# A change to a kernel

A Trainium2 kernel in Tile. Each change is traced through the code before it is run; then its result is given, and at the end why.

## The inputs

From the reference program:

~~~python
kernel_name = 'mk_recurrent_d1_jaxref_r4_19e06c'
def setup_inputs(seed: int=0):
    np.random.seed(seed)
    _w = jnp.asarray
    def _L0_attn_setup():
        import jax, jax.numpy as jnp
        import numpy as np
        EMBED_DIM = 256
        NUM_HEADS = 16
        CONTEXT = 250
        MAX_PERIOD = 10000.0
        HEAD_DIM = EMBED_DIM // NUM_HEADS
        def _apply_rope(q, k):
            B, H, T, D = q.shape
            ds = jnp.arange(D // 2, dtype=jnp.float32)
            freqs = jnp.exp(ds * (-np.log(MAX_PERIOD) * 2.0 / D))
            ts = jnp.arange(T, dtype=jnp.float32)
            ang = ts[:, None] * freqs[None, :]
            cos = jnp.cos(ang)
            sin = jnp.sin(ang)
            def rot(x):
                xr = x.reshape(B, H, T, D // 2, 2)
                xa, xb = (xr[..., 0], xr[..., 1])
                ya = xa * cos - xb * sin
                yb = xa * sin + xb * cos
                return jnp.stack([ya, yb], axis=-1).reshape(B, H, T, D)
            return (rot(q), rot(k))
        key = jax.random.key(seed)
        k1, k2, k3 = jax.random.split(key, 3)
        B, T = (2, 512)
        query = jax.random.normal(k1, (B, T, EMBED_DIM), jnp.float32)
        in_proj_w = jax.random.normal(k2, (3 * EMBED_DIM, EMBED_DIM), jnp.float32) * EMBED_DIM ** (-0.5)
        out_proj_w = jax.random.normal(k3, (EMBED_DIM, EMBED_DIM), jnp.float32) * EMBED_DIM ** (-0.5)
        return {'query': query, 'in_proj_w': in_proj_w, 'out_proj_w': out_proj_w}
    _L0_attn_in = _L0_attn_setup()
    def _L0_ffn_setup():
        import jax, jax.numpy as jnp
        import numpy as np
        import math
        D_IN = 256
        FEATURES = (1024, 1024, 256)
        BATCH, SEQ = (8, 512)
        def _conn_dense(kernel_bool, x):
            w = jnp.where(kernel_bool, jnp.float32(1.0), jnp.float32(-1.0))
            return x @ w
        key = jax.random.key(seed)
        kx, kk0, kk1, kk2 = jax.random.split(key, 4)
        x = jax.random.normal(kx, (BATCH, SEQ, D_IN), dtype=jnp.float32)
        k0 = jax.random.randint(kk0, (2 * D_IN, FEATURES[0]), 0, 2).astype(jnp.bool_)
        k1 = jax.random.randint(kk1, (FEATURES[0], FEATURES[1]), 0, 2).astype(jnp.bool_)
        k2 = jax.random.randint(kk2, (FEATURES[1], FEATURES[2]), 0, 2).astype(jnp.bool_)
        s0 = jnp.asarray(1.0 / math.sqrt(2 * D_IN), dtype=jnp.float32)
        s1 = jnp.asarray(1.0 / math.sqrt(FEATURES[0]), dtype=jnp.float32)
        s2 = jnp.asarray(1.0 / math.sqrt(FEATURES[1]), dtype=jnp.float32)
        return {'x': x, 'k0': k0, 'k1': k1, 'k2': k2, 's0': s0, 's1': s1, 's2': s2}
    _L0_ffn_in = _L0_ffn_setup()
    _d = {'L0_attn_query': _L0_attn_in['query'], 'L0_attn_in_proj_w': _L0_attn_in['in_proj_w'], 'L0_attn_out_proj_w': _L0_attn_in['out_proj_w'], 'L0_ffn_k0': _L0_ffn_in['k0'], 'L0_ffn_k1': _L0_ffn_in['k1'], 'L0_ffn_k2': _L0_ffn_in['k2'], 'L0_ffn_s0': _L0_ffn_in['s0'], 'L0_ffn_s1': _L0_ffn_in['s1'], 'L0_ffn_s2': _L0_ffn_in['s2']}
    _x0 = _d['L0_attn_query']
    _d['L0_attn_query'] = jax.random.normal(jax.random.fold_in(jax.random.key(seed), 1), (8, 512, 256), dtype=_x0.dtype)
    del _x0
    return _d
~~~

## The kernel

This version passes the check below. Parts that the changes do not touch are left out, as marked.

~~~python
import heapq
import itertools
from contextlib import ExitStack
import concourse.bass as bass
import concourse.tile as tile
from concourse import mybir
from concourse.bass import ds, ts
from concourse.masks import make_identity
from concourse._compat import with_exitstack
F32 = mybir.dt.float32
F32R = mybir.dt.float32r
F16 = mybir.dt.float16
U8 = mybir.dt.uint8
AF = mybir.ActivationFunctionType
ALU = mybir.AluOpType
HEADS = 16
CONTEXT = 250
MAX_PERIOD = 10000.0
EPS = 1e-5
MASKED = -1e30
LEAST, MOST = 1e-20, 1e30
LEAST_VAR = 1e-11
# ... lines 23 to 37 left out
):
    nc = tc.nc
    P = 128
    B, T, E = x.shape
    H = HEADS
    D = E // H
    NT = T // P
    EC = E // P
    F0, F1 = k0.shape[1], k1.shape[1]
    NF0, NF1 = F0 // P, F1 // P
    SEEN = (CONTEXT + P) // 2 * 2
    WIN = 3 * P
    NG = H // 4
    assert CONTEXT <= 2 * P and D == 16 and EC == 2 and NT == 4 and NG == 4
    const = ctx.enter_context(tc.tile_pool(name="const", bufs=1))
    xpool = ctx.enter_context(tc.tile_pool(name="xpool", bufs=1))
    one = ctx.enter_context(tc.tile_pool(name="one", bufs=1))
    stacks = ctx.enter_context(tc.tile_pool(name="stacks", bufs=2))
    turned = ctx.enter_context(tc.tile_pool(name="turned", bufs=1))
    work = ctx.enter_context(tc.tile_pool(name="work", bufs=2))
    small = ctx.enter_context(tc.tile_pool(name="small", bufs=4))
    hpool = ctx.enter_context(tc.tile_pool(name="hpool", bufs=1))
    probs = ctx.enter_context(tc.tile_pool(name="probs", bufs=2))
    dram = ctx.enter_context(tc.tile_pool(name="dram", bufs=2, space=bass.MemoryType.DRAM))
    PSUM = bass.MemoryType.PSUM
    ps_s = ctx.enter_context(tc.tile_pool(name="ps_s", bufs=2, space=PSUM))
    ps_o = ctx.enter_context(tc.tile_pool(name="ps_o", bufs=1, space=PSUM))
    ps_m = ctx.enter_context(tc.tile_pool(name="ps_m", bufs=3, space=PSUM))
    xs = {}
    def load_x(b, t):
        xs[b, t] = xpool.tile([P, E], F32, tag=f"x{t}", name=f"x_{b}_{t}")
        queue = nc.scalar if b == 0 and t >= NT // 2 else nc.sync
        queue.dma_start(xs[b, t], x[b, ts(t, P), :])
    raw = ctx.enter_context(ExitStack())
    raw_pool = raw.enter_context(tc.tile_pool(name="raw", bufs=1))
    s_sb = const.tile([P, 5], F32, name="s_sb")
    first_half, second_half = s_sb[:, 3:4], s_sb[:, 4:5]
    wqkv_sb = const.tile([P, EC, 3 * E], F32, name="wqkv_sb")
    wo_sb = const.tile([P, EC, E], F32, name="wo_sb")
    rope_sb = const.tile([P, 2, T], F32, name="rope_sb")
    kb0 = raw_pool.tile([P, 2 * EC, F0], U8, name="kb0")
    kb1 = raw_pool.tile([P, NF0, F1], U8, name="kb1")
    kb2 = raw_pool.tile([P, NF1, E], U8, name="kb2")
    for t in range(NT):
        load_x(0, t)
    nc.scalar.dma_start(s_sb, s)
    for n in (1, 0, 2):
        nc.scalar.dma_start(
            wqkv_sb[:, :, ts(n, E)], w_qkv[:, ts(n, E)].rearrange("(c p) f -> p c f", p=P)
        )
    nc.sync.dma_start(kb0, k0.rearrange("(c p) f -> p c f", p=P))
    nc.sync.dma_start(rope_sb, rope.rearrange("i p t -> p i t"))
    nc.scalar.dma_start(kb1, k1.rearrange("(c p) f -> p c f", p=P))
    nc.sync.dma_start(kb2, k2.rearrange("(c p) f -> p c f", p=P))
    nc.sync.dma_start(wo_sb, w_o.rearrange("(c p) f -> p c f", p=P))
    ident = const.tile([P, P], F32, name="ident")
    make_identity(nc, ident)
    ones = const.tile([P, NT], F32, name="ones")
    nc.gpsimd.memset(ones, 1.0)
    minus_half = const.tile([P, NT], F32, name="minus_half")
    nc.gpsimd.memset(minus_half, -0.5)
    v_pad = const.tile([P, NT, H // 2, 3, D], F32, name="v_pad")
    nc.gpsimd.memset(v_pad, 1.0)
    counts = const.tile([P, 3 * B], F32, name="counts")
    w0, w1, w2 = (
        {
            p: const.tile(shape, dt, name=f"w{i}{p}_sb")
            for p, dt in (("h", F16), ("l", F32R))
        }
        for i, shape in enumerate(([P, EC, F0], [P, NF0, F1], [P, NF1, E]))
    )
    sgn = const.tile([P, 3], F32, name="sgn")
    sgnx = const.tile([P, 1], F32, name="sgnx")
    sgn2 = const.tile([P, 3], F32, name="sgn2")
    sgnn = const.tile([P, 3], F32, name="sgnn")
    scales = const.tile([P, 2], F32, name="scales")
    def signs():
        nc.vector.tensor_scalar(sgn2, s_sb[:, 0:3], 0.0, None, ALU.is_gt)
        nc.vector.tensor_scalar(sgnn, s_sb[:, 0:3], 0.0, None, ALU.is_lt)
        nc.vector.tensor_tensor(sgn, sgn2, sgnn, ALU.subtract)
        nc.vector.tensor_scalar(sgnx, sgn[:, 0:1], X_SCALE, None, ALU.mult)
        nc.vector.tensor_scalar(sgn2, sgn, 2.0 * W1_SCALE, None, ALU.mult)
        nc.vector.tensor_scalar(sgnn, sgn, -W1_SCALE, None, ALU.mult)
    def make_w0h(c):
        nc.vector.tensor_tensor(w0["h"][:, c], kb0[:, c], kb0[:, EC + c], ALU.subtract)
    def make_w0l(c):
        nc.scalar.copy(w0["l"][:, c], w0["h"][:, c])
    def make_w1(f, p, engine):
        w, k = w1[p][:, :, ts(f, P)], kb1[:, :, ts(f, P)]
        if engine is nc.scalar:
            nc.scalar.activation(w, k, AF.Identity, bias=sgnn[:, 1:2], scale=sgn2[:, 1:2])
        else:
            engine.tensor_scalar(w, k, sgn2[:, 1:2], sgnn[:, 1:2], ALU.mult, ALU.add)
    def make_w2():
        for p in "hl":
            nc.gpsimd.tensor_scalar(w2[p], kb2, 2.0, -1.0, ALU.mult, ALU.add)
        mag = small.tile([P, 3], F32, tag="mag", name="mag")
        nc.vector.tensor_tensor(mag, s_sb[:, 0:3], sgn, ALU.mult)
        nc.vector.tensor_scalar(
            mag[:, 0:1], mag[:, 0:1], 8.0 / (X_SCALE * W1_SCALE), mag[:, 1:2],
            ALU.mult, ALU.mult,
        )
        nc.vector.tensor_tensor(scales[:, 0:1], mag[:, 0:1], s_sb[:, 2:3], ALU.mult)
        nc.vector.tensor_scalar(scales[:, 1:2], scales[:, 0:1], -1.0, None, ALU.mult)
    SEQ = 42.0
    L1, L2, L3 = 0.87, 3.45, 1.87
    states = {}
    quick = set()
    def warm(count_):
        pw = ps_o.tile([P, P], F32, tag="po", name="warm")
        for n in range(count_):
            nc.tensor.matmul(pw, ident, ident, start=(n == 0), stop=(n == count_ - 1))
    def run(pieces):
        clock, count_, due = 0.0, itertools.count(), []
        def follow(at, more):
            for delay, f in more if isinstance(more, list) else ():
                heapq.heappush(due, (at + delay, next(count_), f))
        for _, cost, f in sorted(pieces, key=lambda piece: piece[0]):
            while due and due[0][0] <= clock:
                at, _, g = heapq.heappop(due)
                follow(at, g())
# ... lines 159 to 161 left out
        while due:
            at, _, g = heapq.heappop(due)
            follow(at, g())
    def stats(b):
        st = states[b] = {}
        n = 2 if b == 0 else NT
        mv = small.tile([P, NT, 2], F32, tag="mv", name=f"mv_{b}")
        rstd = small.tile([P, NT], F32, tag="rstd", name=f"rstd_{b}")
        st["mv"], st["rstd"] = mv, rstd
        for t in range(NT):
            bn = small.tile([P, 6], F32, tag="bn", name=f"bn_{b}_{t}")
            nc.vector.bn_stats(bn, xs[b, t])
            nc.vector.bn_aggr(mv[:, t, :], bn)
            if (t + 1) % n == 0:
                part = rstd[:, t + 1 - n : t + 1]
                nc.vector.tensor_scalar(part, mv[:, t + 1 - n : t + 1, 1], EPS, None, ALU.add)
                nc.gpsimd.tensor_tensor(part, part, minus_half[:, :n], ALU.pow)
        if b > 0:
            enough(b)
    def enough(b):
        mv = states[b]["mv"]
        nc.vector.scalar_tensor_tensor(
            mv[:, :, 1], mv[:, :, 1], LEAST_VAR, ones, ALU.is_ge, ALU.mult,
            accum_out=counts[:, 2 * B + b : 2 * B + b + 1],
        )
    def norm(b, t):
        st = states[b]
        xn = st["xn", t] = work.tile([P, E], F32, tag="xn", name=f"xn_{b}_{t}")
        nc.vector.tensor_scalar(
            xn, xs[b, t], st["mv"][:, t, 0:1], st["rstd"][:, t : t + 1],
            ALU.subtract, ALU.mult,
        )
    def turn_x(b, t, plain=False):
        st = states[b]
        xn = st.pop(("xn", t))
        if t == 0:
            st["xT"] = one.tile([P, EC, T], F32, tag="xT", name=f"xT_{b}")
            if plain:
                st["xp"] = one.tile([P, EC, T], F32, tag="xl", name=f"xp_{b}")
            else:
                for p, dt in (("h", F16), ("l", F32R)):
                    st["x" + p] = one.tile([P, EC, T], dt, tag="x" + p, name=f"x{p}_{b}")
        if b == 0 and not plain and t < 2:
            pt = ps_s.tile([P, 2, T], F32, tag="sc", name=f"xnT_ps_{b}_{t}")
            pt = pt[:, 0, : EC * P].rearrange("p (c q) -> p c q", c=EC)
        else:
            pt = ps_m.tile([P, EC, P], F32, tag="mm", name=f"xnT_ps_{b}_{t}")
        for c in range(EC):
            nc.tensor.transpose(pt[:, c, :], xn[:, ts(c, P)], ident)
        if plain:
            nc.vector.tensor_copy(st["xT"][:, :, ts(t, P)], pt)
            nc.scalar.mul(st["xp"][:, :, ts(t, P)], pt, sgnx)
            return
        hi, lo = (st["x" + p][:, :, ts(t, P)] for p in "hl")
        xT = st["xT"][:, :, ts(t, P)]
        def high():
            nc.scalar.mul(hi, pt, sgnx)
        def parts_():
            nc.vector.tensor_copy(xT, pt)
            high()
        def low():
            nc.vector.scalar_tensor_tensor(lo, pt, sgnx, hi, ALU.mult, ALU.subtract)
        if b == 0:
            nc.scalar.copy(xT, pt)
            st["parts", t] = [high, low]
            if t + 1 == NT:
                first_parts(2, 3)
            return
        return [(0.0, parts_), (0.5, low)]
    def first_parts(*tiles):
        for t in tiles:
            for f in states[0].pop(("parts", t)):
                f()
    def project_v(b, t):
        st = states[b]
        v = ps_m.tile([P, H // 2, 2, D], F32, tag="mm", name=f"v_ps_{b}_{t}")
        for c in range(EC):
            nc.tensor.matmul(
                v.rearrange("p n s d -> p (n s d)"),
                st["xT"][:, c, ts(t, P)],
                wqkv_sb[:, c, 2 * E :],
                start=(c == 0),
                stop=(c == EC - 1),
            )
        return [(0.0, lambda: nc.scalar.copy(v_pad[:, t, :, 0:3:2, :], v))]
    def project(b, what, part):
        st = states[b]
        col = E * "qk".index(what) + P * "ab".index(part)
        if b == 0 and what == "q":
            ps = ps_s.tile([P, 2, T], F32, tag="sc", name=f"{what}{part}_ps_{b}")[:, 0]
        else:
            ps = ps_m.tile([P, T], F32, tag="mm", name=f"{what}{part}_ps_{b}")
        for c in range(EC):
            nc.tensor.matmul(
                ps, wqkv_sb[:, c, ds(col, P)], st["xT"][:, c, :],
                start=(c == 0), stop=(c == EC - 1),
            )
        m = turned.tile(
            [P, 2, T], F32, tag=f"m{part}", name=f"m_{what}{part}_{b}",
            bufs=2 if part == "a" else 1,
        )
        st[what, part] = m
        hi_after, lo_after = (4.0, 5.1) if b else (7, 8.2) if what == "k" else (6, 7.2)
        def times(i):
            nc.vector.tensor_tensor(
                m[:, i], ps, rope_sb[:, i if part == "a" else 1 - i], ALU.mult
            )
        def both():
            times(0)
            times(1)
            if part == "b":
                return [
                    (1.4, lambda: rotate(b, what)),
                    (hi_after, lambda: split_hi(b, what)),
                    (lo_after, lambda: split_lo(b, what)),
                ]
        return [(1.5 if b == 0 and what + part == "qb" else 0.0, both)]
    def rotate(b, what):
        st = states[b]
        m, n = st[what, "a"], st.pop((what, "b"))
        for i, op in enumerate((ALU.subtract, ALU.add)):
            nc.gpsimd.tensor_tensor(m[:, i], m[:, i], n[:, i], op)
    def to_dram(b, what, part, tile_):
        st = states[b]
        for turn in range(2 if what == "q" else 1):
            if part == 0:
                st["dram", what, turn] = dram.tile(
                    [P, 4, T], F32, tag=f"{what}{turn}", name=f"d{what}{turn}_{b}"
                )
            nc.sync.dma_start(
                st["dram", what, turn][:, ds(2 * (part ^ turn), 2), :], tile_.bitcast(F32)
            )
    def split_hi(b, what):
        st = states[b]
        hi = st["hi"] = turned.tile([P, 2, T], F32R, tag="hi", name=f"{what}h_{b}")
        nc.scalar.copy(hi, st[what, "a"])
        to_dram(b, what, 0, hi)
    def split_lo(b, what):
        st = states[b]
        m = st.pop((what, "a"))
        lo = m.bitcast(F32R)
        nc.vector.tensor_tensor(lo, m, st["hi"].bitcast(F32), ALU.subtract)
        to_dram(b, what, 1, lo)
    def stack(b, g):
        st = states[b]
        for what in ("k0", "q0", "q1"):
            t = stacks.tile([P, T], F32R, tag=what, name=f"{what}_{b}_{g}")
            rows = st["dram", what[0], int(what[1])][32 * g : 32 * g + 32]
            nc.sync.dma_start(t.bitcast(F32), rows.rearrange("p n t -> (p n) t"))
            st[what, g] = t
    def prepare(b, plain=False):
        if b == 0:
            at = dict(stats=-40, norm=-38, x=-36, k=0, q=3, v=9.2)
            dx, dp, dv = 1.0, 1.5, 1.5
        else:
            at = dict(stats=9 if b > 1 else 12, norm=14.5, x=16.5, k=22, q=25, v=SEQ + 0.6)
            dx, dp, dv = 1.5, 1.5, 1.0
            at = {n: SEQ * (b - 1) + f for n, f in at.items()}
        out = [(at["stats"], 0, lambda: stats(b))]
        for t in range(NT):
            out += [
                (at["norm"] + dx * t, 0, lambda t=t: norm(b, t)),
                (at["x"] + dx * t, 0.25, lambda t=t: turn_x(b, t, plain)),
                (at["v"] + dv * t, 0.87, lambda t=t: project_v(b, t)),
            ]
        for what in "kq":
            out += [
                (at[what], 1.75, lambda w=what: project(b, w, "a")),
                (at[what] + dp, 1.75, lambda w=what: project(b, w, "b")),
            ]
        return out
    def layer(b, name, src, w, f, part=0, parts_=1, cols=slice(0, T)):
        st = states[b]
        nc_in = w["l"].shape[1]
        if f == 0 and part == 0 and cols.start == 0:
            for p, dt in (("h", F16), ("l", F32R)):
                st[name + p] = hpool.tile(
                    [P, NF0, T], dt, tag=f"{name}{p}", name=f"{name}{p}_{b}"
                )
        if part == 0:
            st["h"] = ps_m.tile([P, T], F32, tag="mm", name=f"h_ps_{b}_{f}")
        ph = st["h"][:, cols]
        of_both = [(p, c) for p in "hl" for c in range(nc_in)]
        n = len(of_both)
        for k in range(n * part // parts_, n * (part + 1) // parts_):
            p, c = of_both[k]
            nc.tensor.matmul(
                ph, w[p][:, c, ts(f, P)], st[src + p][:, c, cols],
                start=(k == 0), stop=(k == n - 1),
            )
        if part + 1 < parts_:
            return
        hi, lo = (st[name + p][:, f, cols] for p in "hl")
        def low():
            nc.vector.scalar_tensor_tensor(lo, ph, 0.0, hi, ALU.max, ALU.subtract)
        high = lambda: nc.scalar.activation(hi, ph, AF.Relu)
        return [(0.0, high), (0.6 if f + 1 < NF0 else 0.0, low)]
    def outputs(b):
        n = 1 if b + 1 < B else 2
        return [(f, ts(half, T // n)) for half in range(n) for f in range(EC)]
    def beside(b, u, tag):
        st = states[b]
        if b + 1 == B and u % 2:
            return st[tag][:, T // 2 :]
        if b + 1 == B and u == 2 and tag == "xr":
            st[tag] = turned.tile([P, 2, T], F32, tag="mb", name=f"xr_{b}_{u}", bufs=1)[:, 0]
        else:
            st[tag] = work.tile([P, T], F32, tag=tag, name=f"{tag}_{b}_{u}", bufs=1)
        return st[tag][:, : T // 2] if b + 1 == B else st[tag]
    def residual(b, u):
        f, cols = outputs(b)[u]
        xr = states[b]["xr", u] = beside(b, u, "xr")
        nc.sync.dma_start(xr, x_t[b, ts(f, P), cols])
    def last(b, u, how):
        st = states[b]
        f, cols = outputs(b)[u]
        if how == "final":
            pz = ps_s.tile([P, 2, T], F32, tag="sc", name=f"z_ps_{b}_{u}")[:, 0, : T // 2]
        else:
            pz = ps_m.tile([P, T], F32, tag="mm", name=f"z_ps_{b}_{u}")
            if b + 1 == B:
                pz = pz[:, : T // 2]
        if how == "at once":
            for c in range(NF1):
                nc.tensor.matmul(
                    pz, w2["l"][:, c, ts(f, P)].bitcast(F32), st["h2p"][:, c, cols],
                    start=(c == 0), stop=(c == NF1 - 1),
                )
# ... lines 390 to 396 left out
        if cols.start == 0:
            st["gate of", f] = outs.tile([P, T], F32, tag=f"gate{f}", name=f"gate_{b}_{f}")
# ... lines 399 to 402 left out
            def ends():
                nc.scalar.activation(den, pz, AF.Exp, scale=scales[:, 1:2])
                nc.scalar.activation(den, den, AF.Identity, bias=1.0)
                return [(0.0 if u == 2 else 0.88, ready)]
            def ready():
                nc.vector.reciprocal(den, den)
                nc.vector.scalar_tensor_tensor(
                    gate, pz, scales[:, 0:1], den, ALU.mult, ALU.mult
                )
            return [(0.0, ends)]
        def scale():
            nc.vector.tensor_scalar(gate, pz, scales[:, 0:1], None, ALU.mult)
            if how != "later":
                return [(7.5 if u == 0 else 11.0, lambda: gate_ready(b, u))]
        return [(0.0, scale)]
    def plain_ffn(b):
        st = states[b]
        for name, src, w in (("h1p", "xp", w0["l"]), ("h2p", "h1p", w1["l"])):
            h = st[name] = hpool.tile(
# ... lines 422 to 424 left out
            for f in range(NF0):
                ps = ps_m.tile([P, T], F32, tag="mm", name=f"f_h_{b}_{f}")
# ... lines 427 to 432 left out
    def gate_ready(b, u):
        st = states[b]
# ... lines 435 to 437 left out
        width = T // 2 if b + 1 == B else T
        def add():
            nc.gpsimd.tensor_scalar(den, den, 1.0, None, ALU.add)
            return [(0.9 + 1.1 * k, lambda k=k: invert_(k)) for k in range(2)]
        def invert_(k):
            part = den[:, ts(k, width // 2)]
            nc.vector.reciprocal(part, part)
            if k == 1:
                return [(1.8, lambda: nc.gpsimd.tensor_tensor(gate, gate, den, ALU.mult))]
        return [(0.5, add)]
    HALF = NF1 * L2 / 2 + 2 * L3
    def last_at(b, u):
        if b + 1 < B:
            return SEQ * (b + 1) + 4 * L1 * (u + 1) + 2 * L3 * u
        return SEQ * b + NF0 * L1 + NT * L3 + HALF * (u // 2 + 1) - 2 * L3 + L3 * (u % 2)
    def late(b, u):
        if b + 1 == B:
            return last_at(b, 3) + L3 + 0.9 * u
        return SEQ * (b + 1) + (33.5 + 6.4 * u if b + 2 < B else 19.2 + 5.0 * u)
    def finish_ffn(b, u, how):
        quick.add(last_at(b, u))
        out = [(last_at(b, u), L3 * (2 if b + 1 < B else 1), lambda: last(b, u, how))]
        if how == "later":
            out.append((late(b, u) - 4.5, 0, lambda: gate_ready(b, u)))
        return out
# ... lines 463 to 507 left out
    used = [[n for n, step_ in enumerate(steps) if g in {x[0] for x in step_}] for g in range(NG)]
    pending = []
    def once(f):
        calls = [f]
        return lambda: calls.pop()() if calls else None
    def scores(b, i):
        st = states[b]
        sc = [
            ps_s.tile([P, 2, T], F32, tag="sc", name=f"sc_{b}_{i}_{half}")
# ... lines 517 to 519 left out
        for g, j, first, n in steps[i]:
# ... lines 521 to 533 left out
    def exponentials(b, i, sc, n):
        p = probs.tile([P, 4, T], F32, tag="p", name=f"p_{b}_{i}")
        def exps():
            half_of(0)
            return [(0.3, second)]
        def half_of(half):
            nc.scalar.activation(
                p[:, 2 * half : 2 * half + 2, :n], sc[half][:, :, :n], AF.Exp,
                scale=D ** -0.5,
            )
# ... lines 544 to 548 left out
        for g, j, first, n in steps[i]:
# ... lines 550 to 564 left out
    def v_columns(j, g, r):
        of_pair = v_pad[:, j, 4 * (g // 2) + r].rearrange("p three d -> p (three d)")
        return of_pair[:, ds(D * (g % 2), 2 * D)]
    over = []
    def values(b, i, p):
        st = states[b]
        blocks, off = [], 0
        for g, j, first, n in steps[i]:
# ... lines 573 to 579 left out
        if now[0][1:3] == (0, 0):
            st["po"] = ps_o.tile([P, T], F32, tag="po", name=f"po_{b}_{g}")
            st["group"] = g
        po = st["po"]
        done = i >= used[g][-1]
        for k, (_, j, first, n, p_, off) in enumerate(now):
            for r in range(4):
                nc.tensor.matmul(
                    po[32 * r : 32 * r + 32, ds(j * P + first, n)],
                    v_columns(j, g, r),
                    p_[:, r, ds(off, n)],
                    start=(j == 0),
                    stop=(done and k == len(now) - 1),
                    skip_group_check=True,
                )
        if done:
            return [(0.0, lambda: keep(b, g, po))]
    def keep(b, g, po):
        st = states[b]
        if g % 2 == 0:
            for name, rows in (("V", first_half), ("S", second_half)):
                tile_ = st["half", name] = outs.tile(
                    [P, T], F32, tag=f"{name}{g // 2}", name=f"{name}_{b}_{g}",
                    bufs=2 if name == "V" else 1,
                )
                nc.scalar.mul(tile_, po, rows)
        else:
            for name, rows in (("V", second_half), ("S", first_half)):
                tile_ = st[name, g // 2] = st.pop(("half", name))
                nc.vector.scalar_tensor_tensor(tile_, po, rows, tile_, ALU.mult, ALU.add)
    def flush():
        if pending:
            *before, of_step = pending.pop()
            for f in before:
                f()
            return values(*of_step)
    def step(b, i):
        sc, n = scores(b, i)
        had = len(pending)
        more = flush() or []
        p, masks, exps = exponentials(b, i, sc, n)
        pending.append((exps, masks, (b, i, p)))
        return [(-0.7 if had else 0.0, exps)] + more
    def attention(b, among):
        first, end = SEQ * b + (20.6 if b == 0 else 0.0), ends_at(b)
        inside = sorted((at, cost) for at, cost, _ in among if first <= at < end)
        whole = sum(cost for _, cost in inside)
        times, done = [], 0.0
        places = {}
        for at, cost in inside:
            if at in quick or b == 0:
                places[at] = done
            done += cost
        for n in range(len(steps)):
            at = min(places, key=lambda at: abs(places[at] * len(steps) - whole * n))
            del places[at]
            times.append(at - 0.01)
        out = []
        for n in range(len(steps)):
            out.append((times[n], 1.7, lambda n=n: step(b, n)))
        for g in range(NG):
            at = times[used[g - 2][-1]] + 0.01 if g > 1 else first - (10.0 if b else 2.0)
            if b and g == 1:
                at = first + 0.01
            out.append((at, 0, lambda g=g: stack(b, g)))
        if b + 1 == B:
            out.append((end, 0.7, flush))
        return out
    def ends_at(b):
        return SEQ * b + (30.0 if b + 1 == B else SEQ)
    def invert(b, pair, n):
        part = states[b]["S", pair][:, ts(n, T // 4)]
        nc.vector.reciprocal(part, part)
    def divide(b, pair):
        st = states[b]
        V, S = st["V", pair], st["S", pair]
        R = turned.tile([P, 2, T], F32, tag="hi", name=f"R_{b}_{pair}")[:, 0]
        nc.vector.stream_shuffle(R, S, [(n + D) % 32 for n in range(32)])
        def product():
            nc.gpsimd.tensor_tensor(V, V, R, ALU.mult)
            return [(3.0 if b + 1 < B else 0.0, below)]
        def below():
            nc.gpsimd.tensor_scalar(R, S, 1 / MOST, None, ALU.is_ge)
            return [(4.0 if b + 1 < B else 1.5, count)]
        def count():
            n = 2 * b + pair
            nc.vector.scalar_tensor_tensor(
                R, S, 1 / LEAST, R, ALU.is_le, ALU.mult, accum_out=counts[:, n : n + 1]
            )
        return [(2.0, product)]
    def project_o(b, u, final=False):
        st = states[b]
        f, cols = outputs(b)[u]
        xr = st["xr", u]
        pp = ps_m.tile([P, T], F32, tag="mm", name=f"att_ps_{b}_{u}")
        if b + 1 == B:
            pp = pp[:, : T // 2]
        for c in range(EC):
            nc.tensor.matmul(
                pp, wo_sb[:, c, ts(f, P)], st["V", c][:, cols],
                start=(c == 0), stop=(c == EC - 1),
            )
        if final and u in (1, 2):
            if u == 1:
                st["att"] = turned.tile([P, 2, T], F32, tag="ma", name=f"att_{b}", bufs=2)
            att = st["att"][:, u - 1, : T // 2]
            def out_of_psum():
                y = st["gate", u]
                nc.scalar.copy(att, pp)
                nc.gpsimd.tensor_tensor(y, y, att, ALU.mult)
                adder = nc.vector if u == 1 else nc.gpsimd
                adder.tensor_tensor(y, y, xr, ALU.add)
                nc.sync.dma_start(out_t[b, ts(f, P), cols], y)
            return [(0.0, out_of_psum)]
        def product():
            y = st["gate", u]
            nc.vector.tensor_tensor(y, pp, y, ALU.mult)
            return [(0.0 if final else 0.5, store)]
        def store():
            y = st.pop(("gate", u))
            very_last = final and u + 1 == len(outputs(b))
            adder, queue = (nc.vector, nc.scalar) if very_last else (nc.gpsimd, nc.sync)
            adder.tensor_tensor(y, y, xr, ALU.add)
            queue.dma_start(out_t[b, ts(f, P), cols], y)
        return [(0.0, product)]
    def finish(b, final=False):
        out = []
        for u in range(len(outputs(b))):
            out.append((
                late(b, u), 1.75 if b + 1 < B else 0.87,
                lambda u=u: project_o(b, u, final),
            ))
        return out
    def divisions(b):
        out = []
        for pair in range(2):
            if b + 1 < B:
                first, d = (SEQ * b + 30.0, 2.0) if pair == 0 else (SEQ * (b + 1) + 4.2, 2.0)
            else:
                first, d = SEQ * b + (20.0 if pair == 0 else 30.6), 1.3
            for n in range(4):
                out.append((first + d * n, 0, lambda p=pair, n=n: invert(b, p, n)))
            out.append((first + d * 4, 0, lambda p=pair: divide(b, p)))
        return out
    whole = small.tile([1, 1], mybir.dt.int32, tag="whole", name="whole")
    def add_up():
        total = ps_m.tile([1, 3 * B], F32, tag="mm", name="total")
        nc.tensor.matmul(total, ones[:, 0:1], counts, start=True, stop=True)
        found_f = small.tile([1, 1], F32, tag="found", name="found_f")
        nc.vector.tensor_reduce(found_f, total, mybir.AxisListType.X, ALU.add)
        nc.vector.tensor_copy(whole, found_f)
    outs = None
    def swap():
        nonlocal outs
        raw.close()
        outs = ctx.enter_context(tc.tile_pool(name="outs", bufs=1))
    everything = [
        (-34.6, 0, signs), (-40.5, 0, lambda: warm(9)), (-34.7, 0, lambda: warm(2)),
        (-32.5, 0, lambda: warm(1)), (-31.0, 0, lambda: enough(0)),
        (-32.7, 0, lambda: first_parts(0, 1)),
        (19.2, 0, make_w2), (22.5, 0, swap), (SEQ * (B - 1) + 45.0, 0, add_up),
    ]
    for c in range(EC):
        everything += [
            (-34.4 if c == 0 else -32.8, 0, lambda c=c: make_w0h(c)),
            (-32.9 if c == 0 else -32.6, 0, lambda c=c: make_w0l(c)),
        ]
    for w, f, at, engine in (
        ("l", 0, -20, nc.gpsimd), ("l", 1, -19, nc.gpsimd), ("l", 2, 5.1, nc.gpsimd),
        ("h", 0, -17, nc.scalar), ("h", 1, -16, nc.scalar), ("h", 2, 5.2, nc.gpsimd),
        ("l", 3, 11.8, nc.gpsimd), ("l", 4, 11.9, nc.gpsimd), ("l", 5, 12.0, nc.gpsimd),
        ("l", 6, 19.3, nc.gpsimd), ("l", 7, 19.4, nc.gpsimd), ("h", 3, 15.2, nc.scalar),
        ("h", 4, 17.0, nc.scalar), ("h", 5, 18.7, nc.scalar), ("h", 6, 20.4, nc.scalar),
        ("h", 7, 22.2, nc.scalar),
    ):
        everything.append((at, 0, lambda f=f, w=w, e=engine: make_w1(f, w, e)))
    for b in range(B):
        everything += prepare(b) + ffn(b)
        for u in range(len(outputs(b))):
            how = "later" if b + 1 < B else "soon" if u < 2 else "final"
            everything += finish_ffn(b, u, how)
        for t in range(NT):
            if b + 1 < B:
                at = SEQ * b + 1.5 if b else 2.0
                everything.append((at + t, 0, lambda b=b, t=t: load_x(b + 1, t)))
        everything += divisions(b) + finish(b, b + 1 == B)
    for b in range(B):
        everything += attention(b, everything)
    ET = mybir.EngineType
# ... lines 769 to 772 left out
    def shifted(b, g, t, r, po):
        st = states[b]
        row = slice(32 * r, 32 * r + 32)
        j0 = max(0, t - 2)
        n = (t + 1 - j0) * P
        h = 4 * g + r
        sc = ps_s.tile([P, 2, T], F32, tag="sc", name=f"f_sc_{b}_{t}_{h}")
        for turn in range(2):
            nc.tensor.matmul(
                sc[:, 0, :n],
                st[f"q{turn}", g][row, ts(t, P)],
                st["k0", g][row, ds(j0 * P, n)],
                start=(turn == 0),
                stop=(turn == 1),
            )
        p = probs.tile([P, 4, WIN], F32, tag="p", name=f"f_p_{b}_{t}_{h}")
        x_, e, eT = p[:, 0, :n], p[:, 1, :n], p[:, 2, :]
        nc.scalar.copy(x_, sc[:, 0, :n])
        off = (t - j0) * P
        nc.gpsimd.affine_select(
            out=x_, in_=x_, compare_op=ALU.is_ge, fill=MASKED,
            base=off, pattern=[[-1, n]], channel_multiplier=1,
        )
        nc.gpsimd.affine_select(
            out=x_, in_=x_, compare_op=ALU.is_ge, fill=MASKED,
            base=CONTEXT - 1 - off, pattern=[[1, n]], channel_multiplier=-1,
        )
        top = small.tile([P, 1], F32, tag="top", name=f"f_top_{b}_{t}_{h}")
# ... lines 801 to 803 left out
        pt = ps_s.tile([P, 2, T], F32, tag="sc", name=f"f_pt_{b}_{t}_{h}")
# ... lines 805 to 815 left out
    with tc.If(found < n_rows):
        for b in range(B):
# ... lines 818 to 823 left out
            for g in range(NG):
                stack(b, g)
                po = ps_o.tile([P, T], F32, tag="po", name=f"f_po_{b}_{g}")
# ... lines 827 to 832 left out
def _rope(t, d):
    import numpy as np
    i = np.arange(d // 2, dtype=np.float32)
    freqs = np.exp(i * np.float32(-np.log(MAX_PERIOD) * 2.0 / d)).astype(np.float32)
    ang = np.arange(t, dtype=np.float32)[:, None] * freqs[None, :]
    both = np.stack([np.cos(ang).T, np.sin(ang).T])
    return np.tile(both, (1, HEADS, 1)).astype(np.float32)
def kernel(**inputs):
# ... lines 841 to 845 left out
    B, T, E = x.shape
    D = E // HEADS
# ... lines 848 to 851 left out
    s = np.tile(np.array(scales + [0, 0], np.float32), (128, 1))
# ... lines 853 to 869 left out
    for name, a in laid_out.items():
        a = np.ascontiguousarray(a)
        arrays[f"in_{name}_dram"] = a
        args.append(
            nc.dram_tensor(
# ... lines 875 to 877 left out
    args.append(nc.dram_tensor("out_dram", (B, E, T), F32, kind="ExternalOutput").ap())
# ... lines 879 to 883 left out
~~~

## The check

Each version is built for the chip and then run in the instruction-level simulator with its race detector on. The run must end, and the outputs must be finite and agree with the reference within bounds. A version can fail by a data race, a semaphore race, a deadlock, NaN or inf, wrong values, a read of memory that it has not written, or a refusal by the build. The simulator fills memory that was never written with NaN and refuses most reads of bytes that still belong to an earlier tile. Tile gives a tile its slot at its first write; tiles of one tag take their slots in the order in which the code first writes them, while other ready work may be reordered; a deadlock over slots is found when the kernel is built.

## Change 1, to the kernel above

~~~diff
--- before.py
+++ after.py
@@ -99,6 +99,8 @@
     v_pad = const.tile([P, NT, H // 2, 3, D], F32, name="v_pad")
     nc.gpsimd.memset(v_pad, 1.0)
     counts = const.tile([P, 3 * B], F32, name="counts")
+    moments = const.tile([P, 2, 32], F32, name="moments")
+    nc.gpsimd.memset(moments, 0.0)
     w0, w1, w2 = (
         {
             p: const.tile(shape, dt, name=f"w{i}{p}_sb")
@@ -165,35 +167,61 @@
     def stats(b):
         st = states[b] = {}
         n = 2 if b == 0 else NT
-        mv = small.tile([P, NT, 2], F32, tag="mv", name=f"mv_{b}")
-        rstd = small.tile([P, NT], F32, tag="rstd", name=f"rstd_{b}")
-        st["mv"], st["rstd"] = mv, rstd
+        mv = st["mv"] = moments[:, b % 2, : 3 * NT].rearrange("p (i t) -> p t i", t=NT)
         for t in range(NT):
             bn = small.tile([P, 6], F32, tag="bn", name=f"bn_{b}_{t}")
             nc.vector.bn_stats(bn, xs[b, t])
-            nc.vector.bn_aggr(mv[:, t, :], bn)
+            nc.vector.bn_aggr(mv[:, t, 1:3], bn)
             if (t + 1) % n == 0:
-                part = rstd[:, t + 1 - n : t + 1]
-                nc.vector.tensor_scalar(part, mv[:, t + 1 - n : t + 1, 1], EPS, None, ALU.add)
+                part = mv[:, t + 1 - n : t + 1, 0]
+                nc.vector.tensor_scalar(part, mv[:, t + 1 - n : t + 1, 2], EPS, None, ALU.add)
                 nc.gpsimd.tensor_tensor(part, part, minus_half[:, :n], ALU.pow)
         if b > 0:
             enough(b)
     def enough(b):
         mv = states[b]["mv"]
         nc.vector.scalar_tensor_tensor(
-            mv[:, :, 1], mv[:, :, 1], LEAST_VAR, ones, ALU.is_ge, ALU.mult,
+            mv[:, :, 2], mv[:, :, 2], LEAST_VAR, ones, ALU.is_ge, ALU.mult,
             accum_out=counts[:, 2 * B + b : 2 * B + b + 1],
         )
+    raw_xT = {}
+    def load_xT(b):
+        raw_xT[b] = one.tile([P, EC, T], F32, tag="xT", name=f"xT_{b}")
+        nc.sync.dma_start(raw_xT[b], x_t[b].rearrange("(c p) t -> p c t", p=P))
+    def lay_down(b):
+        turned_ = small.tile([P, 32], F32, tag="turned", name=f"moments_{b}")
+        nc.vector.transpose(turned_, moments[:, b % 2])
+        d = states[b]["moments"] = dram.tile([2 * NT, P], F32, tag="moments", name=f"d_{b}")
+        for q in range(P // 32):
+            nc.sync.dma_start(d[:, ts(q, 32)], turned_[32 * q : 32 * q + 2 * NT, :])
+    def lay_over(b):
+        st = states[b]
+        of_all = st["of_all"] = turned.tile(
+            [P, 2, T], F32, tag="mb", name=f"of_all_{b}", bufs=1
+        )
+        d = st["moments"].rearrange("(i t) p -> i (t p)", i=2)
+        nc.sync.dma_start(of_all, d.partition_broadcast(P))
+    def norm_turned(b, c):
+        st = states[b]
+        if c == 0:
+            st["xT"] = raw_xT.pop(b)
+            for p, dt in (("h", F16), ("l", F32R)):
+                st["x" + p] = one.tile([P, EC, T], dt, tag="x" + p, name=f"x{p}_{b}")
+        xT = st["xT"][:, c]
+        for i, op in ((1, ALU.subtract), (0, ALU.mult)):
+            nc.vector.tensor_tensor(xT, xT, st["of_all"][:, i], op)
+        hi, lo = (st["x" + p][:, c] for p in "hl")
+        def low():
+            nc.vector.scalar_tensor_tensor(lo, xT, sgnx, hi, ALU.mult, ALU.subtract)
+        return [(0.8, lambda: nc.scalar.mul(hi, xT, sgnx)), (1.3, low)]
     def norm(b, t):
-        st = states[b]
-        xn = st["xn", t] = work.tile([P, E], F32, tag="xn", name=f"xn_{b}_{t}")
+        mv, xn = states[b]["mv"], xs[b, t]
         nc.vector.tensor_scalar(
-            xn, xs[b, t], st["mv"][:, t, 0:1], st["rstd"][:, t : t + 1],
-            ALU.subtract, ALU.mult,
+            xn, xn, mv[:, t, 1:2], mv[:, t, 0:1], ALU.subtract, ALU.mult
         )
     def turn_x(b, t, plain=False):
         st = states[b]
-        xn = st.pop(("xn", t))
+        xn = xs.pop((b, t))
         if t == 0:
             st["xT"] = one.tile([P, EC, T], F32, tag="xT", name=f"xT_{b}")
             if plain:
@@ -201,7 +229,10 @@
             else:
                 for p, dt in (("h", F16), ("l", F32R)):
                     st["x" + p] = one.tile([P, EC, T], dt, tag="x" + p, name=f"x{p}_{b}")
-        if b == 0 and not plain and t < 2:
+        if not plain and t == 2:
+            pt = ps_o.tile([P, T], F32, tag="po", name=f"xnT_ps_{b}_{t}")
+            pt = pt[:, : EC * P].rearrange("p (c q) -> p c q", c=EC)
+        elif not plain and t < 2:
             pt = ps_s.tile([P, 2, T], F32, tag="sc", name=f"xnT_ps_{b}_{t}")
             pt = pt[:, 0, : EC * P].rearrange("p (c q) -> p c q", c=EC)
         else:
@@ -213,28 +244,24 @@
             nc.scalar.mul(st["xp"][:, :, ts(t, P)], pt, sgnx)
             return
         hi, lo = (st["x" + p][:, :, ts(t, P)] for p in "hl")
-        xT = st["xT"][:, :, ts(t, P)]
-        def high():
-            nc.scalar.mul(hi, pt, sgnx)
-        def parts_():
-            nc.vector.tensor_copy(xT, pt)
-            high()
-        def low():
-            nc.vector.scalar_tensor_tensor(lo, pt, sgnx, hi, ALU.mult, ALU.subtract)
-        if b == 0:
-            nc.scalar.copy(xT, pt)
-            st["parts", t] = [high, low]
-            if t + 1 == NT:
-                first_parts(2, 3)
-            return
-        return [(0.0, parts_), (0.5, low)]
+        nc.scalar.copy(st["xT"][:, :, ts(t, P)], pt)
+        st["parts", t] = [
+            lambda: nc.scalar.mul(hi, pt, sgnx),
+            lambda: nc.vector.scalar_tensor_tensor(lo, pt, sgnx, hi, ALU.mult, ALU.subtract),
+        ]
+        if t + 1 == NT:
+            first_parts(0, 1)
     def first_parts(*tiles):
         for t in tiles:
             for f in states[0].pop(("parts", t)):
                 f()
     def project_v(b, t):
         st = states[b]
-        v = ps_m.tile([P, H // 2, 2, D], F32, tag="mm", name=f"v_ps_{b}_{t}")
+        if b == 0:
+            v = ps_s.tile([P, 2, T], F32, tag="sc", name=f"v_ps_{b}_{t}")[:, 0, :E]
+            v = v.rearrange("p (n s d) -> p n s d", s=2, d=D)
+        else:
+            v = ps_m.tile([P, H // 2, 2, D], F32, tag="mm", name=f"v_ps_{b}_{t}")
         for c in range(EC):
             nc.tensor.matmul(
                 v.rearrange("p n s d -> p (n s d)"),
@@ -244,24 +271,30 @@
                 stop=(c == EC - 1),
             )
         return [(0.0, lambda: nc.scalar.copy(v_pad[:, t, :, 0:3:2, :], v))]
-    def project(b, what, part):
+    def project(b, what, part, half=None):
         st = states[b]
         col = E * "qk".index(what) + P * "ab".index(part)
         if b == 0 and what == "q":
             ps = ps_s.tile([P, 2, T], F32, tag="sc", name=f"{what}{part}_ps_{b}")[:, 0]
+        elif half == 1:
+            ps = st.pop(part)
         else:
             ps = ps_m.tile([P, T], F32, tag="mm", name=f"{what}{part}_ps_{b}")
-        for c in range(EC):
-            nc.tensor.matmul(
-                ps, wqkv_sb[:, c, ds(col, P)], st["xT"][:, c, :],
-                start=(c == 0), stop=(c == EC - 1),
-            )
+            st[part] = ps
+        for cols in [slice(0, T)] if half is None else [ts(half, T // 2)]:
+            for c in range(EC):
+                nc.tensor.matmul(
+                    ps[:, cols], wqkv_sb[:, c, ds(col, P)], st["xT"][:, c, cols],
+                    start=(c == 0), stop=(c == EC - 1),
+                )
+        if half == 0:
+            return
         m = turned.tile(
             [P, 2, T], F32, tag=f"m{part}", name=f"m_{what}{part}_{b}",
             bufs=2 if part == "a" else 1,
         )
         st[what, part] = m
-        hi_after, lo_after = (4.0, 5.1) if b else (7, 8.2) if what == "k" else (6, 7.2)
+        hi_after, lo_after = (4.0, 5.1) if b else (4.5, 5.7) if what == "k" else (5, 6.2)
         def times(i):
             nc.vector.tensor_tensor(
                 m[:, i], ps, rope_sb[:, i if part == "a" else 1 - i], ALU.mult
@@ -310,25 +343,41 @@
             nc.sync.dma_start(t.bitcast(F32), rows.rearrange("p n t -> (p n) t"))
             st[what, g] = t
     def prepare(b, plain=False):
-        if b == 0:
+        if b == 0 or plain:
             at = dict(stats=-40, norm=-38, x=-36, k=0, q=3, v=9.2)
-            dx, dp, dv = 1.0, 1.5, 1.5
+            dp, dv = 1.5, 1.5
         else:
-            at = dict(stats=9 if b > 1 else 12, norm=14.5, x=16.5, k=22, q=25, v=SEQ + 0.6)
-            dx, dp, dv = 1.5, 1.5, 1.0
+            at = dict(load=9, stats=9, down=10.5, over=12, norm=16.8, k=21.8, q=24.8, v=SEQ + 0.6)
+            if b == 1:
+                at.update(load=18.65, stats=15, down=18, over=18.7, norm=24.8, k=26.6, q=28.4)
+            dp, dv = 1.5, 1.0
             at = {n: SEQ * (b - 1) + f for n, f in at.items()}
         out = [(at["stats"], 0, lambda: stats(b))]
+        if "over" in at:
+            out += [
+                (at["load"], 0, lambda: load_xT(b)), (at["down"], 0, lambda: lay_down(b)),
+                (at["over"], 0, lambda: lay_over(b)),
+                (at["norm"], 0, lambda: norm_turned(b, 0)),
+                (at["norm"] + 1.2, 0, lambda: norm_turned(b, 1)),
+            ]
         for t in range(NT):
-            out += [
-                (at["norm"] + dx * t, 0, lambda t=t: norm(b, t)),
-                (at["x"] + dx * t, 0.25, lambda t=t: turn_x(b, t, plain)),
-                (at["v"] + dv * t, 0.87, lambda t=t: project_v(b, t)),
-            ]
+            if "over" not in at:
+                out += [
+                    (at["norm"] + t, 0, lambda t=t: norm(b, t)),
+                    (at["x"] + t, 0.25, lambda t=t: turn_x(b, t, plain)),
+                ]
+            out.append((at["v"] + dv * t, 0.87, lambda t=t: project_v(b, t)))
         for what in "kq":
-            out += [
-                (at[what], 1.75, lambda w=what: project(b, w, "a")),
-                (at[what] + dp, 1.75, lambda w=what: project(b, w, "b")),
-            ]
+            for n, part in enumerate("ab"):
+                if b == 0 and what == "k" and not plain:
+                    out += [
+                        (-34.3 if n == 0 else -32.95, 0.87, lambda p=part: project(b, "k", p, 0)),
+                        (at["k"] + dp * n, 0.87, lambda p=part: project(b, "k", p, 1)),
+                    ]
+                else:
+                    out.append((
+                        at[what] + dp * n, 1.75, lambda w=what, p=part: project(b, w, p),
+                    ))
         return out
     def layer(b, name, src, w, f, part=0, parts_=1, cols=slice(0, T)):
         st = states[b]
@@ -638,7 +687,9 @@
         for n in range(len(steps)):
             out.append((times[n], 1.7, lambda n=n: step(b, n)))
         for g in range(NG):
-            at = times[used[g - 2][-1]] + 0.01 if g > 1 else first - (10.0 if b else 2.0)
+            at = times[used[g - 2][-1]] + 0.01 if g > 1 else first - (
+                3.5 if b == 0 else 4.0 if b == 1 else 9.0
+            )
             if b and g == 1:
                 at = first + 0.01
             out.append((at, 0, lambda g=g: stack(b, g)))
@@ -646,7 +697,7 @@
             out.append((end, 0.7, flush))
         return out
     def ends_at(b):
-        return SEQ * b + (30.0 if b + 1 == B else SEQ)
+        return SEQ * b + (36.0 if b + 1 == B else SEQ)
     def invert(b, pair, n):
         part = states[b]["S", pair][:, ts(n, T // 4)]
         nc.vector.reciprocal(part, part)
@@ -716,7 +767,7 @@
             if b + 1 < B:
                 first, d = (SEQ * b + 30.0, 2.0) if pair == 0 else (SEQ * (b + 1) + 4.2, 2.0)
             else:
-                first, d = SEQ * b + (20.0 if pair == 0 else 30.6), 1.3
+                first, d = SEQ * b + (24 if pair == 0 else 36.6), 1.3
             for n in range(4):
                 out.append((first + d * n, 0, lambda p=pair, n=n: invert(b, p, n)))
             out.append((first + d * 4, 0, lambda p=pair: divide(b, p)))
@@ -734,9 +785,9 @@
         raw.close()
         outs = ctx.enter_context(tc.tile_pool(name="outs", bufs=1))
     everything = [
-        (-34.6, 0, signs), (-40.5, 0, lambda: warm(9)), (-34.7, 0, lambda: warm(2)),
-        (-32.5, 0, lambda: warm(1)), (-31.0, 0, lambda: enough(0)),
-        (-32.7, 0, lambda: first_parts(0, 1)),
+        (-34.6, 0, signs), (-40.5, 0, lambda: warm(9)), (-34.7, 0, lambda: warm(0)),
+        (-31.0, 0, lambda: enough(0)),
+        (-32.7, 0, lambda: first_parts(2, 3)),
         (19.2, 0, make_w2), (22.5, 0, swap), (SEQ * (B - 1) + 45.0, 0, add_up),
     ]
     for c in range(EC):
~~~

### Trace

1. Hunks in order.
 - Setup: new const tile `moments` [P,2,32], memset to 0.0 on GpSimd.
 - `stats`/`enough`: the tags `mv` and `rstd` go; `mv` becomes a view [P,4,3] of `moments[:, b % 2, :12]`.
 - New `load_xT`, `lay_down`, `lay_over`, `norm_turned`: tags `xT`, `turned` (small), `moments` (DRAM), `mb`, `xh`, `xl`.
 - `norm`: in place on `xs`; tag `xn` goes. `turn_x`: pops `xs`; t=2 moves to `po`; only batch 0 and the plain path use it.
 - `project_v`: batch 0 moves to `sc`. `project`: `half` splits the columns of k for batch 0; delays change.
 - `prepare`: new times. `attention`, `ends_at`, `divisions`: times. `everything`: `warm(0)`, `warm(1)` removed, `first_parts(2, 3)`.

2. Layout of `moments`. With `"p (i t) -> p t i", t=NT`, element (t,i) sits at column 4i+t. `bn_aggr(mv[:, t, 1:3], bn)` writes mean at 4+t and variance at 8+t; rstd goes to t. For b=0, t=1, the part is columns 0..1, computed from 8..9; t=3 gives 2..3 from 10..11. `pow` runs on GpSimd over SBUF only. `norm` subtracts `mv[:, t, 1:2]` and multiplies by `mv[:, t, 0:1]`: mean and rstd, both F32. `enough` overwrites only columns 8..11, after they were used for rstd. Columns 12..31 come from the memset, so the transpose reads no unwritten bytes.

3. Does the detour through DRAM give the right tokens? The Trainium skill's page on VectorE says its transpose works in 32×32 blocks. So `turned_[32q+j, n] = moments[32q+n, j]`. For q=3, rows 96..103 hold rstd t=0..3 and mean t=0..3 for partitions 96..127, written to `d[:, 96:128]`. All 128 columns of all 8 rows are written. `"(i t) p -> i (t p)"` has strides 128 and 1, so it merges to [2,512], token t*128+p. After `partition_broadcast`, `of_all[:,0]` is rstd and `of_all[:,1]` the mean. The loop `((1, ALU.subtract), (0, ALU.mult))` uses them in the correct order. The source repeats, not the destination, and the DRAM tile is tracked by Tile, so the read waits for four writes.

4. Who writes the raw `xT`? `x_t[b]` is [E,T], as `residual` indexes it `x_t[b, ts(f, P), cols]`; `(c p) t -> p c t` matches `xT[:, c, tokens]`. One load per batch 1..7, popped at c=0. The slot has one buffer. Batch 0's last reader is `project_v(0,3)` at 9.2+4.5=13.7; the load for b=1 is at 18.65. For b=2, v of batch 1 reads at 42.6..45.6 and the load is at 42+9=51. The old readers are all emitted earlier, so the DMA waits on work that can finish.

5. Do `norm_turned` and its users line up? For b=1: lay_down 18, lay_over 18.7, norms 24.8 and 26.0, k at 26.6. For b=4: base 126, stats 135, down 136.5, over 138, norms 142.8 and 144.0, k 147.8. For b=7: base 252, k at 273.8. Both column chunks of `xT` are normalised in program order before `project`. The `hi` multiply follows by 0.8 and `low` by 1.3; `low` reads `hi`, and Tile orders ScalarE to VectorE.

6. Can tag `mb` deadlock? `of_all_1` follows `m_qb_0`, whose rotate is due about 3 after its projection at 4.5, against 18.7. For b=2, `m_qb_1` is projected at 29.9 and `of_all_2` comes at 54. Each `of_all` is last read by the second norm, before `m_kb`. The last batch's `xr_7_2` follows all of them. Tag `hi`: for b=1 the last split is near 29.9+5.1=35 and `R_0_0` at 30+8=38; later batches finish near 31.4 of their period. The clock adjustment in `run` is left out; by the printed times the order is free of cycles.

7. PSUM at the start. Banks: `sc` 2×2, `po` 1, `mm` 3, eight in all, unchanged. Transposes t=0,1 take both `sc` slots, t=2 takes `po`, t=3 takes `mm`. k halves come at -34.3 (ka) and -32.95 (kb), so the `mm` order is ka, xnT_3, kb: exactly three slots. xnT_3 is freed by `first_parts(2, 3)` at -32.7, while ka and kb are held until 0 and 1.5. Could `layer` starve with one slot? Each `h` is read by its own high and low on ScalarE and VectorE, which do not wait on the k tiles. Half 1 reuses existing tiles and needs no new slot. The times in `ffn` are left out, but one slot cycles without a circular wait.

8. Do the k halves spoil each other? Half 0 writes columns 0..255 with start and stop; half 1 starts columns 256..511 in the same bank. The Trainium skill's PSUM page says `first_mm` clears bits over the whole bank but not data. Half 0's accumulation ended before that, so its sums survive. Half 0 at -34.3 needs `xT` tokens 0..255, from t=0,1 at -36 and -35. `st.pop(part)` finds the tile put there by the `else` branch. m is made only after half 1.

9. `first_parts` order: `turn_x(3)` calls `(0, 1)`, whose entries exist; the later call pops 2 and 3. `signs` at -34.6 writes `sgnx` before -33. The `po` slot is free again at -32.7, well before `values`. For v of batch 0, `[:, 0, :E]` is 256 columns of the bank; four tiles rotate through two slots, each released by its ScalarE copy.

10. `warm(0)` calls `tile()` and issues no matmul. Does the empty `po` tile hold the only slot? A slot is given at the first write, and this tile has none, so it takes none and `xnT_ps_0_2` can have it. How the builder treats a tile without accessors is not otherwise shown.

11. `xs` in place: for batch 0 the transposes read the normalised tile; `load_x(1, t)` at 2.0+t reuses the slot after them. Batches 1..7 are read only by `stats`; b=2 loads at 43.5..46.5 and has stats at 51.

12. Stacks: b=0 at 20.6-3.5=17.1; the q low part is due near 4.5+1.5+6.2=12.2. b=1: 38 against 35. b≥2: 33 against 31.4 in the period. The DRAM rows are written first, though with the clock rule unseen the last margin is narrow. Last batch: flush 36, invert 36.6; `keep` has delay 0.0 and falls between, as 30 and 30.6 did. Pair 0 at 24 keeps the two-thirds point of the attention span.

13. Plain path: `b == 0 or plain` gives the old dictionary and avoids `over`; `half` stays None; t=2 uses `mm` because of `not plain`. The loading lines there are left out. SBUF falls: `xn` frees 2 KiB, the added tiles take 256 and 512 bytes.

14. No printed line yields a certain fault. The riskiest new access is the broadcast read of `d` in `lay_over`; it closes on the four `ts(q, 32)` writes that cover the whole DRAM tile and precede it. The remaining doubts are the unwritten tile of `warm(0)` and slot order under the unseen clock of `run`. The forecast is a pass.

Verdict before the run: it passes the check (chance of passing: 77 in 100).

### Result

The version read memory that it had not written, or went out of bounds.

~~~text
RuntimeError: Attempt to read data for sbuf tensor counts_131 (id: 21) accessed memory that's partially uninitialized
~~~

## Trying a fix

The message names `counts_131`: part of the tile `counts` was unwritten when read. Its printed reader is the matmul of `add_up`, over all 3 * B = 24 columns. `enough` fills columns 16 to 23, the `count` of `divide` columns 0 to 15. With 36.6 in `divisions`, the last batch's pair 1 is divided at 36.6 + 4 * 1.3 = 41.8; `product` follows by 2.0, `below` by 0, `count` by 1.5, hence 45.3. `add_up` still stands at 45.0, so column 15 is read before the code writes it, and Tile has no earlier write to wait for. The old 30.6 gave 39.3. The sum must come after that count. Advancing the division would bring it before the flush at 36, so `add_up` has to move.

~~~diff
--- before.py
+++ after.py
@@ -789,5 +789,5 @@
         (-31.0, 0, lambda: enough(0)),
         (-32.7, 0, lambda: first_parts(2, 3)),
-        (19.2, 0, make_w2), (22.5, 0, swap), (SEQ * (B - 1) + 45.0, 0, add_up),
+        (19.2, 0, make_w2), (22.5, 0, swap), (SEQ * (B - 1) + 49.0, 0, add_up),
     ]
     for c in range(EC):
~~~

At 49.0 the sum follows the count at 45.3. If the left-out clock adds costs, the two `last` pieces at 45.78 and 47.65 alone add 3.74, above the needed 3.5. All other columns are written earlier. `total` now takes its `mm` slot just before the `att_ps` tiles, and its reader is issued with it, so no cycle over slots appears. Space is unchanged. What remains is a fault in the final outputs or in the fallback that the stop hid. Chance of passing: 88 in 100.

The patched version passed the check.

The run confirms the later `add_up` in the simulator; the patched version was not run on a chip. The patch cures the order and gives up no printed part of the change. The try goes too far in "`add_up` has to move": by the printed times the count is only 0.3 late, so a shorter delay before `count` could bring it ahead of the sum too. That alternative was not run. The 45.3, the 0.3 and the 3.74 all rest on the left-out clock lines; the failed run and the passing patch bear out the order itself.

## Why change 1 failed

Tile cannot make a read wait for a write that comes later in the code; the rule comes from program order, not from any engine's timing. Before the change only the printed times kept the order, with 5.7 between `count` and `add_up`. These times are nominal: `run` sorts by them, but followers come due on a clock whose advancing lines are left out.

A chip would meet the fault too, by the code's own logic (not run): an old value in column 15 enters `total`, then `whole`, evidently the value behind `tc.If(found < n_rows)`. The fallback decision would not depend on the last pair's check, though the output might still come out right.

The trace in hindsight. Step 12 went wrong. It wrote "flush 36, invert 36.6" and checked for this pair only what comes before the inversion, not what is fixed in time after it. The followers of the last inversion were printed, down to `accum_out=counts[:, n : n + 1]`.

Step 1 listed the edits to `everything` without noting that `(SEQ * (B - 1) + 45.0, 0, add_up)` was left in place as context.

`counts` also has no memset, unlike the new `moments`, so every column needs its writer first. Step 2 looked at `enough` for the columns of `moments` only, and no step listed the writers of `counts`. Step 14's "No printed line yields a certain fault" fails for that reason. The patched version keeps `warm(0)` and passes, so the doubt in step 10 was not a fault.

To carry over. When a change delays a piece in a list ordered by times, add up the whole chain of delayed followers and compare its end with every fixed-time reader of what the chain writes, including readers that the diff leaves untouched.
